# Fewer spilled chunks in the first pass and half-size products for four chunks of the second pass, with the buffers, banks and semaphores that go with them

A Trainium2 kernel in raw Bass, reviewed for correctness before it was run.

## The reference

~~~python
import numpy as np
import jax
import jax.numpy as jnp
def _softmax(x, axis=-1):
    return jax.nn.softmax(x, axis=axis)
def _gelu(x):
    return jax.nn.gelu(x, approximate=True)
def _silu(x):
    return jax.nn.silu(x)
def _sigmoid(x):
    return jax.nn.sigmoid(x)
def _layernorm(x, axis=-1, eps=1e-5):
    m = jnp.mean(x, axis=axis, keepdims=True)
    v = jnp.var(x, axis=axis, keepdims=True)
    return (x - m) / jnp.sqrt(v + eps)
def _scatter_add(tgt, idx, src, axis=0):
    return tgt.at[idx].add(src)
def _segment_sum(src, seg, n):
    return jax.ops.segment_sum(src, seg, n)
kernel_name = 'mk_conv_preact_d1_conv_nchw512_05ad7e'
def setup_inputs(seed: int = 0):
    np.random.seed(seed)
    _w = jnp.asarray
    def _rec_inputs():
        import jax
        import jax.numpy as jnp
        _gk = jax.random.key(seed)
        x = -8.268e-05 + 0.9999 * jax.random.normal(jax.random.fold_in(_gk, 1), (32, 512, 56, 56), jnp.float32)
        return x
    x = _rec_inputs()
    def _L0_conv_setup():
        import jax, jax.numpy as jnp
        import numpy as np
        IN_C = 512
        OUT_C = 512
        S = 1
        EPS = 1e-05
        key = jax.random.key(seed)
        k1, k2 = jax.random.split(key)
        x = jax.random.normal(k1, (32, IN_C, 56, 56), dtype=jnp.float32)
        conv = jax.random.normal(k2, (IN_C + (OUT_C - 1) * S, 1, 1), dtype=jnp.float32)
        gamma = jnp.ones((OUT_C,), dtype=jnp.float32)
        beta = jnp.zeros((OUT_C,), dtype=jnp.float32)
        return {'x': x, 'conv': conv, 'gamma': gamma, 'beta': beta}
    _L0_conv_all = _L0_conv_setup()
    _L0_conv_in = {k: v for k, v in _L0_conv_all.items() if k in ('conv', 'gamma', 'beta', )}
    del _L0_conv_all
    return {
        "x": x,
        "L0_conv_conv": _L0_conv_in["conv"],
        "L0_conv_gamma": _L0_conv_in["gamma"],
        "L0_conv_beta": _L0_conv_in["beta"],
    }
def reference(x, L0_conv_conv, L0_conv_gamma, L0_conv_beta):
    import jax
    import jax.numpy as jnp
    def _L0_conv_ref(x, conv, gamma, beta):
        import jax, jax.numpy as jnp
        import numpy as np
        IN_C = 512
        OUT_C = 512
        S = 1
        EPS = 1e-05
        idx = jnp.arange(IN_C)[None, :] + S * jnp.arange(OUT_C)[:, None]
        kernel = conv[:, 0, 0][idx]
        out = jnp.einsum('bchw,oc->bohw', x, kernel)
        mean = jnp.mean(out, axis=(0, 2, 3), keepdims=True)
        var = jnp.var(out, axis=(0, 2, 3), keepdims=True)
        out = (out - mean) * jax.lax.rsqrt(var + EPS)
        out = out * gamma[None, :, None, None] + beta[None, :, None, None]
        return jax.nn.relu(out)
    def _gn(v, G=32, eps=1e-5):
        B_, C_, H_, W_ = v.shape
        g = v.reshape(B_, G, C_ // G, H_, W_)
        m = jnp.mean(g, axis=(2, 3, 4), keepdims=True)
        s = jnp.var(g, axis=(2, 3, 4), keepdims=True)
        return ((g - m) / jnp.sqrt(s + eps)).reshape(v.shape)
    def _ln_c(v, eps=1e-6):
        m = jnp.mean(v, axis=1, keepdims=True)
        s = jnp.var(v, axis=1, keepdims=True)
        return (v - m) / jnp.sqrt(s + eps)
    def _ln_t(v, eps=1e-5):
        m = jnp.mean(v, axis=-1, keepdims=True)
        s = jnp.var(v, axis=-1, keepdims=True)
        return (v - m) / jnp.sqrt(s + eps)
    def _to_tokens(v):
        B_, C_, H_, W_ = v.shape
        return v.reshape(B_, C_, H_ * W_).transpose(0, 2, 1)
    def _from_tokens(t, like):
        B_, C_, H_, W_ = like.shape
        return t.transpose(0, 2, 1).reshape(B_, C_, H_, W_)
    x = x + _L0_conv_ref(_gn(x), L0_conv_conv, L0_conv_gamma, L0_conv_beta)
    return x
_drawn_inputs = setup_inputs
def setup_inputs(seed=0):
    import zlib
    import numpy as np
    out = dict(_drawn_inputs(seed))
    spreads = {'L0_conv_gamma': (1.0, 0.2), 'L0_conv_beta': (0.0, 0.1)}
    factors = {}
    for name, (base, spread) in spreads.items():
        noise = np.random.default_rng([zlib.crc32(name.encode()), seed]).standard_normal(out[name].shape)
        drawn = base * np.exp(spread * noise) if base else spread * noise
        out[name] = jnp.asarray(drawn.astype(out[name].dtype))
    for name, factor in factors.items():
        out[name] = (out[name] * factor).astype(out[name].dtype)
    return out
~~~

## The kernel before

This version passed the check below.

~~~python
from contextlib import ExitStack
import numpy as np
import concourse.bass as bass
from concourse import mybir
F32 = mybir.dt.float32
F16 = mybir.dt.float16
ALU = mybir.AluOpType
ACT = mybir.ActivationFunctionType
AX_X = mybir.AxisListType.X
P = 128
GROUPS = 32
GN_EPS = 1e-5
BN_EPS = 1e-5
G_SCALE = 64.0
W_MAX = 1024.0
SPILLED = (2, 4, 6, 9, 11, 13)
THREE = (0, 2, 3, 4, 6, 7, 9, 10, 11, 13)
STORE_LAG = 4
def conv_block_kernel(nc, x, conv, gamma, beta, group_avg, out):
    B, C, S = x.shape
    CT = C // P
    NCH = 7
    N = S // NCH
    PAIRS = B // 2
    U = 2 * NCH
    WCOLS = (2 * CT - 1) * P
    DCOLS = (CT - 1) * P
    NBANK = 7
    TAPS = conv.shape[0]
    NSP = len(SPILLED)
    FORMED = [l for l in range(U) if l not in SPILLED]
    NF = len(FORMED)
    assert NF % 2 == 0 and FORMED[:2] == [0, 1]
    NT = len(THREE)
    CH = CT // 2
    YS = 3
    YT = NSP // YS
    SPLITS = 3
    assert NSP % YS == 0 and NT % 2 == 0 and set(SPILLED) <= set(THREE)
    BLOCKS = []
    for l in range(U):
        if l in THREE:
            BLOCKS += [(l, "both", 0), (l, "both", 1), (l, "low", 0), (l, "high", 0), (l, "low", 1), (l, "high", 1)]
        else:
            BLOCKS += [(l, "whole", ot) for ot in range(CT)]
    NB = len(BLOCKS)
    FIRST = [min(b for b in range(NB) if BLOCKS[b][0] == l) for l in range(U)] + [NB]
    SUMS = [(0, "low", 0), (2, "high", 0), (1, "low", 1), (3, "high", 1)]
    RESULTS = []
    for l in range(U):
        if l in SPILLED:
            RESULTS.append((l, 0))
        else:
            r = FORMED.index(l) - 2
            RESULTS.append((FORMED[r], 0) if r >= 0 else (FORMED[r + NF], -1))
    PLACE = {l: q + (U if offset else 0) for q, (l, offset) in enumerate(RESULTS)}
    RELEASE = [PLACE[FORMED[r - 2]] + 1 - 2 - (U if r < 2 else 0) for r in range(NF)]
    pairs = "(j h) (t p) s -> j h p t s"
    x_v = x.rearrange(pairs, h=2, p=P)
    out_v = out.rearrange(pairs, h=2, p=P)
    y_scratch = nc.dram_tensor("y_scratch", (PAIRS, NSP, P, CT * N), F32, kind="Internal").ap()
    y_v = y_scratch.rearrange("j i p (t s) -> j i p t s", t=CT)
    hankel_src = bass.AP(conv.tensor, 0, [[1, P], [1, WCOLS]])
    conv_rows = bass.AP(conv.tensor, 0, [[0, P], [1, TAPS]])
    with ExitStack() as ctx:
        def sb(name, shape, dt=F32):
            return ctx.enter_context(nc.sbuf_tensor(name, shape, dt))
        def sem(name):
            return ctx.enter_context(nc.semaphore(name))
        xbuf = sb("xbuf", [P, 2, CT, S])
        split = sb("split", [P, SPLITS, 2, CT + CH, N], F16)
        y_sb = sb("y_sb", [P, YS, CT, N])
        work = sb("work", [P, 4 * CT * N])
        hankel = work[:, 0:WCOLS]
        diffs = work[:, WCOLS:WCOLS + 2 * DCOLS].rearrange("p (a u) -> p a u", a=2)
        taps = work[:, WCOLS + 2 * DCOLS:WCOLS + 2 * DCOLS + TAPS]
        chunks = work[:, :].rearrange("p (i t n) -> p i t n", i=4, t=CT)
        y_tmp = chunks[:, 0]
        both_sb = chunks[:, 1].rearrange("p (a t) n -> p a t n", a=2)
        x_sum = chunks[:, 2].rearrange("p (a t) n -> p a t n", a=2)
        g2 = chunks[:, 0:2]
        r2 = chunks[:, 2:4]
        w_hi = sb("w_hi", [P, WCOLS], F16)
        w_lo = sb("w_lo", [P, WCOLS], F16)
        d_hi = sb("d_hi", [P, 2, DCOLS], F16)
        d_lo = sb("d_lo", [P, 2, DCOLS], F16)
        gavg = sb("gavg", [P, P])
        gam = sb("gam", [P, CT])
        bet = sb("bet", [P, CT])
        w_scale = sb("w_scale", [P, 4])
        x_stats = sb("x_stats", [P, 2, CT, NCH, 6])
        x_mv = sb("x_mv", [P, CT, 2])
        g_mean = sb("g_mean", [P, CT])
        dev = sb("dev", [P, CT])
        dev2 = sb("dev2", [P, CT])
        g_e = sb("g_e", [P, CT])
        g_var = sb("g_var", [P, CT])
        g_std = sb("g_std", [P, CT])
        g_r = sb("g_r", [P, CT])
        g_t = sb("g_t", [P, CT])
        coef = sb("coef", [P, 2, 2, CT])
        coef_all = sb("coef_all", [P, B, 2, CT])
        y_stats = sb("y_stats", [P, CT, NCH, 6])
        y_mv = sb("y_mv", [P, CT, B, 2])
        y_mv1 = sb("y_mv1", [P, CT, 2])
        fence = sb("fence", [P, 1])
        m_stats = sb("m_stats", [P, CT, 6])
        m_mv = sb("m_mv", [P, CT, 2])
        v_sum = sb("v_sum", [P, CT])
        b_var = sb("b_var", [P, CT])
        b_std = sb("b_std", [P, CT])
        b_r = sb("b_r", [P, CT])
        b_t = sb("b_t", [P, CT])
        bn_a = sb("bn_a", [P, CT])
        bn_b = sb("bn_b", [P, CT])
        banks = [ctx.enter_context(nc.psum_tensor(f"y_ps{i}", [P, 512], F32)) for i in range(NBANK)]
        stat_ps = ctx.enter_context(nc.psum_tensor("stat_ps", [P, 512], F32))
        banks2 = banks + [stat_ps]
        conv_in = sem("conv_in")
        const_in = sem("const_in")
        x_in = [[sem(f"x_in_{h}_{k}") for k in range(NCH)] for h in range(2)]
        w_ready = sem("w_ready")
        mv_ready = sem("mv_ready")
        gm_ready = sem("gm_ready")
        ge_ready = sem("ge_ready")
        gv_ready = sem("gv_ready")
        var_ready = sem("var_ready")
        std_ready = sem("std_ready")
        coef_ready = sem("coef_ready")
        g_ready = sem("g_ready")
        hi_ready = sem("hi_ready")
        lo_ready = sem("lo_ready")
        lo1_ready = sem("lo1_ready")
        x_sum_ready = sem("x_sum_ready")
        sum_hi_ready = sem("sum_hi_ready")
        sum_lo_ready = sem("sum_lo_ready")
        y_done = sem("y_done")
        both_moved = sem("both_moved")
        y_summed = sem("y_summed")
        y_counted = sem("y_counted")
        y_out = [sem(f"y_out_{i}") for i in range(YS)]
        dve_link = sem("dve_link")
        bvar_ready = sem("bvar_ready")
        bstd_ready = sem("bstd_ready")
        bn_ready = sem("bn_ready")
        y_back = [sem(f"y_back_{i}") for i in range(YS)]
        coef2_ready = sem("coef2_ready")
        g2_ready = sem("g2_ready")
        hi2_ready = sem("hi2_ready")
        lo2_ready = sem("lo2_ready")
        y2_done = sem("y2_done")
        relu_ready = sem("relu_ready")
        spill_link = sem("spill_link")
        sum_ready = sem("sum_ready")
        out_done = [sem(f"out_done_{i}") for i in range(U)]
        block = ctx.enter_context(nc.Block())
        def cols(k):
            return slice(k * N, (k + 1) * N)
        @block.sync
        def _(sp):
            sp.dma_start(taps, conv_rows).then_inc(conv_in, 16)
            sp.dma_start(hankel, hankel_src).then_inc(conv_in, 16)
            sp.dma_start(gavg[:, :], group_avg).then_inc(const_in, 16)
            with nc.allow_non_contiguous_dma(reason="two vectors of 512 values"):
                sp.dma_start(gam[:, :], gamma.rearrange("(t p) -> p t", p=P)).then_inc(const_in, 16)
                sp.dma_start(bet[:, :], beta.rearrange("(t p) -> p t", p=P)).then_inc(const_in, 16)
            def at(view, i, base):
                return view[base] if type(i) is int else view[base:][i]
            def chunk(view, i, base, l):
                return at(view, i, base)[l // NCH][:, :, cols(l % NCH)]
            def load_x(i, base, l):
                h, k = l // NCH, l % NCH
                sp.dma_start(xbuf[:, h, :, cols(k)], chunk(x_v, i, base, l)).then_inc(x_in[h][k], 16)
            def store_y(i, base, l):
                spill = SPILLED.index(l)
                slot = spill % YS
                sp.wait_ge(y_summed, CT * (NT * (i + base) + THREE.index(l) + 1))
                sp.dma_start(at(y_v, i, base)[spill], y_sb[:, slot]).then_inc(y_out[slot], 16)
            for l in range(U):
                load_x(0, 0, l)
            def pair(i, base, first=False, last=False):
                for l in range(U):
                    lagged = (l - 2) % U
                    if lagged in SPILLED and not (first and l < 2):
                        store_y(i, base + (l - 2) // U, lagged)
                    sp.wait_ge(lo_ready, U * (i + base) + l + 1)
                    sp.wait_ge(lo1_ready, U * (i + base) + l + 1)
                    load_x(i, 0 if last else base + 1, l)
            pair(0, 0, first=True)
            with sp.Fori(0, PAIRS - 2) as i:
                pair(i, 1)
            pair(0, PAIRS - 1, last=True)
            for l in range(U - 2, U):
                if l in SPILLED:
                    store_y(0, PAIRS - 1, l)
            def load_y(i, base, spill):
                sp.dma_start(y_sb[:, spill % YS], at(y_v, i, base)[spill]).then_inc(y_back[spill % YS], 16)
            for slot in range(YS):
                sp.wait_ge(y_out[slot], 16 * YT * PAIRS)
                sp.wait_ge(y_counted, CT * (U * (PAIRS - 1) + SPILLED[NSP - YS + slot] + 1))
                load_y(0, 0, slot)
            def store_out(i, base, q):
                l, offset = RESULTS[q]
                sp.wait_ge(sum_ready, U * (i + base) - 2 + q + 1)
                sp.dma_start(chunk(out_v, i, base + offset, l),
                             xbuf[:, l // NCH, :, cols(l % NCH)]).then_inc(out_done[l], 16)
            def reload_x(i, base, l):
                sp.wait_ge(out_done[l], 16 * (i + base))
                load_x(i, base, l)
            def pair2(i, base, first=False, last=False):
                for q in range(U):
                    if first and q < 2:
                        continue
                    store_out(i, base, q)
                    if RESULTS[q][0] in SPILLED:
                        spill = SPILLED.index(RESULTS[q][0]) + YS
                        if spill < NSP:
                            load_y(i, base, spill)
                        elif not last:
                            load_y(i, base + 1, spill - NSP)
                    if q >= STORE_LAG and not (first and q < STORE_LAG + 2):
                        l, offset = RESULTS[q - STORE_LAG]
                        if not (last and offset == 0):
                            reload_x(i, base + offset + 1, l)
                    if q < STORE_LAG and not first:
                        l, offset = RESULTS[q - STORE_LAG + U]
                        reload_x(i, base + offset, l)
            pair2(0, 0, first=True)
            with sp.Fori(0, PAIRS - 2) as i:
                pair2(i, 1)
            pair2(0, PAIRS - 1, last=True)
            for q in range(2):
                store_out(0, PAIRS, q)
            for l in range(U):
                sp.wait_ge(out_done[l], 16 * PAIRS)
        @block.vector
        def _(dve):
            v = nc.vector
            links = [0, 0]
            def link(ins):
                links[1] += 1
                ins.then_inc(dve_link, 1)
                dve.wait_ge(dve_link, links[0] + links[1])
            def count_x(j, l):
                h, k = l // NCH, l % NCH
                dve.wait_ge(x_in[h][k], 16 * (j + 1))
                for ct in range(CT):
                    last = v.bn_stats(x_stats[:, h, ct, k, :], xbuf[:, h, ct, cols(k)])
                return last
            def pass_wait(source):
                v.tensor_copy(fence[:, :], source)
            def channel_moments(h):
                pass_wait(x_stats[:, h, 0, NCH - 1, 0:1])
                for ct in range(CT):
                    last = v.bn_aggr(x_mv[:, ct, :], x_stats[:, h, ct, :, :].rearrange("p k s -> p (k s)"))
                last.then_inc(mv_ready, 1)
            def second_moments(image):
                dve.wait_ge(gm_ready, image + 1)
                link(v.tensor_copy(g_mean[:, :], stat_ps[:, 0:CT]))
                link(v.tensor_tensor(dev[:, :], x_mv[:, :, 0], g_mean[:, :], ALU.subtract))
                link(v.tensor_tensor(dev2[:, :], dev[:, :], dev[:, :], ALU.mult))
                v.tensor_tensor(g_e[:, :], x_mv[:, :, 1], dev2[:, :], ALU.add).then_inc(ge_ready, 1)
            def variance(image):
                dve.wait_ge(gv_ready, image + 1)
                v.tensor_scalar(g_var[:, :], stat_ps[:, CT:2 * CT], GN_EPS, None, ALU.add).then_inc(var_ready, 1)
            def newton(r, t, var, std):
                link(v.reciprocal(r, std))
                link(v.tensor_tensor(t, r, r, ALU.mult))
                link(v.tensor_tensor(t, t, var, ALU.mult))
                link(v.tensor_scalar(t, t, -0.5, 1.5, ALU.mult, ALU.add))
            def coefficients(image, h):
                dve.wait_ge(std_ready, image + 1)
                newton(g_r[:, :], g_t[:, :], g_var[:, :], g_std[:, :])
                link(v.scalar_tensor_tensor(coef[:, h, 0, :], g_r[:, :], G_SCALE, g_t[:, :], ALU.mult, ALU.mult))
                link(v.scalar_tensor_tensor(coef[:, h, 1, :], g_mean[:, :], -1.0, coef[:, h, 0, :],
                                            ALU.mult, ALU.mult))
                v.tensor_copy(coef_all[:, image], coef[:, h]).then_inc(coef_ready, 1)
            def make_lo(h, k, place, n):
                dve.wait_ge(hi_ready, n + 1)
                v.tensor_tensor(split[:, place, 1, 0:CH], xbuf[:, h, 0:CH, cols(k)], split[:, place, 0, 0:CH],
                                ALU.subtract).then_inc(lo_ready, 1)
            def sum_y(j, l, first):
                t = THREE.index(l)
                y = y_sb[:, SPILLED.index(l) % YS] if l in SPILLED else y_tmp
                if l in SPILLED and not (first and SPILLED.index(l) < YS):
                    spill = SPILLED.index(l)
                    dve.wait_ge(y_out[spill % YS], 16 * (YT * j + spill // YS))
                for ot, kind, row in SUMS:
                    dve.wait_ge(both_moved, CH * (NT * j + t) + row + 1)
                    block = BLOCKS.index((l, kind, row))
                    dve.wait_ge(y_done, NB * j + block + 1)
                    v.tensor_tensor(y[:, ot, :], banks[block % NBANK][:, 0:N], both_sb[:, t % 2, row, :],
                                    ALU.add).then_inc(y_summed, 1)
            def count_y(j, l):
                if l in THREE:
                    y = y_sb[:, SPILLED.index(l) % YS] if l in SPILLED else y_tmp
                    for place, (ot, _, _) in enumerate(SUMS):
                        dve.wait_ge(y_summed, CT * (NT * j + THREE.index(l)) + place + 1)
                        v.bn_stats(y_stats[:, ot, l % NCH, :], y[:, ot, :]).then_inc(y_counted, 1)
                else:
                    for ot in range(CT):
                        block = FIRST[l] + ot
                        dve.wait_ge(y_done, NB * j + block + 1)
                        v.bn_stats(y_stats[:, ot, l % NCH, :],
                                   banks[block % NBANK][:, 0:N]).then_inc(y_counted, 1)
            def image_moments(image, n):
                dve.wait_ge(y_counted, CT * (n + 1))
                pass_wait(y_stats[:, 0, NCH - 1, 0:1])
                for ot in range(CT):
                    last = v.bn_aggr(y_mv1[:, ot, :], y_stats[:, ot, :, :].rearrange("p k s -> p (k s)"))
                link(last)
                return v.tensor_copy(y_mv[:, :, image, :], y_mv1[:, :, :])
            dve.wait_ge(conv_in, 32)
            link(v.tensor_reduce(w_scale[:, 0:1], taps, AX_X, ALU.max, apply_absolute_value=True))
            link(v.tensor_scalar(w_scale[:, 0:1], w_scale[:, 0:1], 1e-15, 1.0 / W_MAX, ALU.max, ALU.mult))
            link(v.reciprocal(w_scale[:, 1:2], w_scale[:, 0:1]))
            link(v.tensor_scalar(hankel, hankel, w_scale[:, 1:2], None, ALU.mult))
            v.tensor_tensor(diffs[:, 0], hankel[:, 0:DCOLS], hankel[:, CH * P:CH * P + DCOLS], ALU.subtract)
            v.tensor_tensor(diffs[:, 1], hankel[:, CT * P:CT * P + DCOLS], hankel[:, CH * P:CH * P + DCOLS],
                            ALU.subtract)
            link(v.tensor_copy(w_hi[:, :], hankel))
            link(v.tensor_copy(d_hi[:, :, :], diffs))
            v.tensor_tensor(w_lo[:, :], hankel, w_hi[:, :], ALU.subtract)
            v.tensor_tensor(d_lo[:, :, :], diffs, d_hi[:, :, :], ALU.subtract).then_inc(w_ready, 1)
            link(v.tensor_scalar(w_scale[:, 3:4], w_scale[:, 1:2], G_SCALE, None, ALU.mult))
            link(v.tensor_tensor(w_scale[:, 2:3], w_scale[:, 3:4], w_scale[:, 3:4], ALU.mult))
            link(v.tensor_scalar(w_scale[:, 2:3], w_scale[:, 2:3], BN_EPS, None, ALU.mult))
            for l in range(NCH):
                last = count_x(0, l)
            link(last)
            channel_moments(0)
            second_moments(0)
            variance(0)
            coefficients(0, 0)
            links[0], links[1] = links[0] + links[1], 0
            prologue_links = links[0] - 1
            AHEAD = 11
            LAST = (NCH - 1 - AHEAD) % NCH
            PER_IMAGE = 1 + 3 + 4 + 2 + 1
            def pair(j, first=False, last=False):
                for l in range(U):
                    h, k = l // NCH, l % NCH
                    n = U * j + l
                    image = 2 * j + h
                    if k == 0:
                        links[0], links[1] = prologue_links + PER_IMAGE * image, int(first and h == 0)
                    counted = range(l + AHEAD, l + AHEAD + 1)
                    if first and l <= LAST:
                        left = U - NCH + 1
                        counted = range(NCH + left * l // (LAST + 1), NCH + left * (l + 1) // (LAST + 1))
                    for c in counted:
                        if not (last and c >= U):
                            stats = count_x(j + c // U, c % U)
                            if c % NCH == NCH - 1:
                                link(stats)
                                channel_moments(c % U // NCH)
                    make_lo(h, k, l % SPLITS, n)
                    ahead = not (last and h == 1)
                    behind = (l - 2) % U
                    if behind in THREE and not (first and l < 2):
                        sum_y(j + (l - 2) // U, behind, first and l >= 2)
                    if not (first and l < 2):
                        count_y(j + (l - 2) // U, behind)
                    if ahead and k == LAST + 1:
                        second_moments(image + 1)
                    if ahead and k == LAST + 2:
                        variance(image + 1)
                    if ahead and k == LAST + 3:
                        coefficients(image + 1, 1 - h)
                        assert links[1] == PER_IMAGE
                    if k == 1 and not (first and h == 0):
                        image_moments(image - 1, n - 2)
            pair(0, first=True)
            with dve.Fori(1, PAIRS - 1) as j:
                pair(j)
            pair(PAIRS - 1, last=True)
            for l in range(U - 2, U):
                if l in THREE:
                    sum_y(PAIRS - 1, l, False)
                count_y(PAIRS - 1, l)
            links[0], links[1] = prologue_links + PER_IMAGE * (B - 1) + 1, 0
            link(image_moments(B - 1, U * PAIRS - 1))
            for ot in range(CT):
                last = v.bn_stats(m_stats[:, ot, :], y_mv[:, ot, :, 0])
            link(last)
            for ot in range(CT):
                v.bn_aggr(m_mv[:, ot, :], m_stats[:, ot, :])
            link(v.tensor_reduce(v_sum[:, :], y_mv[:, :, :, 1], AX_X, ALU.add))
            link(v.scalar_tensor_tensor(b_var[:, :], v_sum[:, :], 1.0 / B, m_mv[:, :, 1], ALU.mult, ALU.add))
            v.tensor_scalar(b_var[:, :], b_var[:, :], w_scale[:, 2:3], None, ALU.add).then_inc(bvar_ready, 1)
            def batch_coefficients():
                dve.wait_ge(bstd_ready, 1)
                newton(b_r[:, :], b_t[:, :], b_var[:, :], b_std[:, :])
                dve.wait_ge(const_in, 48)
                link(v.tensor_tensor(b_r[:, :], b_r[:, :], b_t[:, :], ALU.mult))
                link(v.tensor_tensor(bn_a[:, :], b_r[:, :], gam[:, :], ALU.mult))
                link(v.tensor_tensor(b_t[:, :], m_mv[:, :, 0], bn_a[:, :], ALU.mult))
                link(v.tensor_tensor(bn_b[:, :], bet[:, :], b_t[:, :], ALU.subtract))
                v.tensor_copy(fence[:, :], bn_b[:, 0:1]).then_inc(bn_ready, 1)
            def make_lo2(r, parity):
                dve.wait_ge(hi2_ready, r + 1)
                v.tensor_tensor(split[:, parity, 1, 0:CT], g2[:, parity], split[:, parity, 0, 0:CT],
                                ALU.subtract).then_inc(lo2_ready, 1)
            def add_formed(j, l):
                h, k, r = l // NCH, l % NCH, FORMED.index(l)
                dve.wait_ge(relu_ready, CT * (NF * j + r + 1))
                v.tensor_tensor(xbuf[:, h, :, cols(k)], xbuf[:, h, :, cols(k)], r2[:, r % 2],
                                ALU.add).then_inc(sum_ready, 1)
            def add_spilled(j, l):
                h, k, spill = l // NCH, l % NCH, SPILLED.index(l)
                slot = spill % YS
                dve.wait_ge(y_back[slot], 16 * (YT * j + spill // YS + 1))
                for ct in range(CT):
                    last = v.tensor_scalar(y_sb[:, slot, ct, :], y_sb[:, slot, ct, :], bn_a[:, ct:ct + 1],
                                           bn_b[:, ct:ct + 1], ALU.mult, ALU.add)
                last.then_inc(spill_link, 1)
                dve.wait_ge(spill_link, NSP * j + spill + 1)
                dve.wait_ge(x_in[h][k], 16 * (PAIRS + j + 1))
                v.scalar_tensor_tensor(xbuf[:, h, :, cols(k)], y_sb[:, slot], 0.0, xbuf[:, h, :, cols(k)],
                                       ALU.max, ALU.add).then_inc(sum_ready, 1)
            def pair2(j, first=False):
                for l in range(U):
                    done, offset = RESULTS[l]
                    if l in SPILLED:
                        add_spilled(j, l)
                        continue
                    r = FORMED.index(l)
                    if not (first and r < 2):
                        add_formed(j + offset, done)
                    make_lo2(NF * j + r, r % 2)
                    if first and r == 0:
                        batch_coefficients()
            pair2(0, first=True)
            with dve.Fori(1, PAIRS) as j:
                pair2(j)
            for l in FORMED[-2:]:
                add_formed(PAIRS - 1, l)
        @block.gpsimd
        def _(pool):
            p = nc.gpsimd
            def pair(j, first=False):
                for l in range(U):
                    h, k, n = l // NCH, l % NCH, U * j + l
                    if l in THREE:
                        t = THREE.index(l)
                        pool.wait_ge(g_ready, n + 1)
                        if not (first and t < 2):
                            pool.wait_ge(sum_hi_ready, NT * j + t - 1)
                        p.tensor_tensor(x_sum[:, t % 2], xbuf[:, h, 0:CH, cols(k)], xbuf[:, h, CH:, cols(k)],
                                        ALU.add).then_inc(x_sum_ready, 1)
                        pool.wait_ge(sum_hi_ready, NT * j + t + 1)
                        p.tensor_tensor(split[:, l % SPLITS, 1, CT:], x_sum[:, t % 2],
                                        split[:, l % SPLITS, 0, CT:], ALU.subtract).then_inc(sum_lo_ready, 1)
                    pool.wait_ge(hi_ready, n + 1)
                    p.tensor_tensor(split[:, l % SPLITS, 1, CH:CT], xbuf[:, h, CH:, cols(k)],
                                    split[:, l % SPLITS, 0, CH:CT], ALU.subtract).then_inc(lo1_ready, 1)
            pool.wait_ge(w_ready, 1)
            pair(0, first=True)
            with pool.Fori(1, PAIRS) as j:
                pair(j)
        @block.scalar
        def _(act):
            a = nc.scalar
            def std(image):
                act.wait_ge(var_ready, image + 1)
                a.activation(g_std[:, :], g_var[:, :], ACT.Sqrt).then_inc(std_ready, 1)
            def normalise(j, l):
                h, k = l // NCH, l % NCH
                if k == 0:
                    act.wait_ge(coef_ready, 2 * j + h + 1)
                for ct in range(CT):
                    last = a.activation(xbuf[:, h, ct, cols(k)], xbuf[:, h, ct, cols(k)], ACT.Identity,
                                        bias=coef[:, h, 1, ct:ct + 1], scale=coef[:, h, 0, ct:ct + 1])
                last.then_inc(g_ready, 1)
            def make_hi(j, l, first):
                h, k, n = l // NCH, l % NCH, U * j + l
                if l in THREE:
                    act.wait_ge(x_sum_ready, NT * j + THREE.index(l) + 1)
                if l >= SPLITS:
                    act.wait_ge(y_done, NB * j + FIRST[l - SPLITS + 1])
                elif not first:
                    before = max(c for c in range(U) if c % SPLITS == l)
                    act.wait_ge(y_done, NB * (j - 1) + FIRST[before + 1])
                if l in THREE:
                    a.copy(split[:, l % SPLITS, 0, CT:], x_sum[:, THREE.index(l) % 2]).then_inc(sum_hi_ready, 1)
                act.wait_ge(g_ready, n + 1)
                a.copy(split[:, l % SPLITS, 0, 0:CT], xbuf[:, h, :, cols(k)]).then_inc(hi_ready, 1)
            def move_both(j, l, reused):
                t = THREE.index(l)
                if reused:
                    act.wait_ge(y_summed, CT * (NT * j + t - 1))
                for row in range(CH):
                    block = BLOCKS.index((l, "both", row))
                    act.wait_ge(y_done, NB * j + block + 1)
                    a.copy(both_sb[:, t % 2, row, :], banks[block % NBANK][:, 0:N]).then_inc(both_moved, 1)
            std(0)
            normalise(0, 0)
            def pair(j, first=False, last=False):
                for l in range(U):
                    if (l - 2) % U in THREE and not (first and l < 2):
                        move_both(j + (l - 2) // U, (l - 2) % U, not (first and THREE.index((l - 2) % U) < 2))
                    make_hi(j, l, first)
                    ahead = not (last and l >= NCH)
                    if l % NCH == 5 and ahead:
                        std(2 * j + l // NCH + 1)
                    if not (last and l == U - 1):
                        normalise(j + (l + 1) // U, (l + 1) % U)
            pair(0, first=True)
            with act.Fori(1, PAIRS - 1) as j:
                pair(j)
            pair(PAIRS - 1, last=True)
            for l in range(U - 2, U):
                if l in THREE:
                    move_both(PAIRS - 1, l, True)
            def fetch_coefficients(image, h):
                a.copy(coef[:, h], coef_all[:, image]).then_inc(coef2_ready, 1)
            def normalise2(j, l):
                h, k, r = l // NCH, l % NCH, FORMED.index(l)
                act.wait_ge(x_in[h][k], 16 * (PAIRS + j + 1))
                for ct in range(CT):
                    last = a.activation(g2[:, r % 2, ct, :], xbuf[:, h, ct, cols(k)], ACT.Identity,
                                        bias=coef[:, h, 1, ct:ct + 1], scale=coef[:, h, 0, ct:ct + 1])
                last.then_inc(g2_ready, 1)
            def make_hi2(n, parity, early):
                act.wait_ge(g2_ready, n + 1)
                if not early:
                    act.wait_ge(y2_done, CT * (n - 1))
                a.copy(split[:, parity, 0, 0:CT], g2[:, parity]).then_inc(hi2_ready, 1)
            def relu(j, l, early):
                r = FORMED.index(l)
                n = NF * j + r
                if not early:
                    act.wait_ge(sum_ready, U * j + RELEASE[r])
                for ot in range(CT):
                    block = CT * r + ot
                    act.wait_ge(y2_done, CT * n + ot + 1)
                    a.activation(r2[:, r % 2, ot, :], banks2[block % len(banks2)][:, 0:N], ACT.Relu,
                                 bias=bn_b[:, ot:ot + 1], scale=bn_a[:, ot:ot + 1]).then_inc(relu_ready, 1)
            def pair2(j, first=False):
                for l in FORMED:
                    h, r = l // NCH, FORMED.index(l)
                    if r == 0 or FORMED[r - 1] // NCH != h:
                        fetch_coefficients(2 * j + h, h)
                        act.wait_ge(coef2_ready, 2 * j + h + 1)
                    n = NF * j + r
                    if not (first and r < 2):
                        act.wait_ge(lo2_ready, n - 1)
                    normalise2(j, l)
                    if first and r == 2:
                        act.wait_ge(bn_ready, 1)
                    if not (first and r < 2):
                        done, offset = RESULTS[l]
                        relu(j + offset, done, first and r < 4)
                    make_hi2(n, r % 2, first and r < 2)
                    if first and r == 0:
                        act.wait_ge(bvar_ready, 1)
                        a.activation(b_std[:, :], b_var[:, :], ACT.Sqrt).then_inc(bstd_ready, 1)
            act.wait_ge(y_done, NB * PAIRS)
            act.wait_ge(y_counted, CT * U * PAIRS)
            pair2(0, first=True)
            with act.Fori(1, PAIRS) as j:
                pair2(j)
            for l in FORMED[-2:]:
                relu(PAIRS - 1, l, False)
        @block.tensor
        def _(pe):
            t = nc.tensor
            def group_means(image):
                pe.wait_ge(mv_ready, image + 1)
                t.matmul(stat_ps[:, 0:CT], gavg[:, :], x_mv[:, :, 0], start=True, stop=True).then_inc(gm_ready, 1)
            def group_variances(image):
                pe.wait_ge(ge_ready, image + 1)
                t.matmul(stat_ps[:, CT:2 * CT], gavg[:, :], g_e[:, :], start=True, stop=True).then_inc(gv_ready, 1)
            def form(ps, parity, ot):
                for ct in range(CT):
                    tile = slice((ct + ot) * P, (ct + ot + 1) * P)
                    hi, lo = split[:, parity, 0, ct, :], split[:, parity, 1, ct, :]
                    t.matmul(ps, w_hi[:, tile], hi, start=(ct == 0), stop=False)
                    t.matmul(ps, w_hi[:, tile], lo, start=False, stop=False)
                    last = t.matmul(ps, w_lo[:, tile], hi, start=False, stop=(ct == CT - 1))
                return last
            def form_half(ps, parity, kind, row):
                if kind == "both":
                    base, w = CT, [(w[:, CH * P:]) for w in (w_hi, w_lo)]
                else:
                    side = int(kind == "high")
                    base, w = side * CH, [w[:, side] for w in (d_hi, d_lo)]
                for c in range(CH):
                    tile = slice((c + row) * P, (c + row + 1) * P)
                    hi, lo = split[:, parity, 0, base + c, :], split[:, parity, 1, base + c, :]
                    t.matmul(ps, w[0][:, tile], hi, start=(c == 0), stop=False)
                    t.matmul(ps, w[0][:, tile], lo, start=False, stop=False)
                    last = t.matmul(ps, w[1][:, tile], hi, start=False, stop=(c == CH - 1))
                return last
            def products(j, l, first):
                pe.wait_ge(lo_ready, U * j + l + 1)
                pe.wait_ge(lo1_ready, U * j + l + 1)
                if l in THREE:
                    pe.wait_ge(sum_lo_ready, NT * j + THREE.index(l) + 1)
                for block in range(FIRST[l], FIRST[l + 1]):
                    earlier = [b for b in range(block) if b % NBANK == block % NBANK]
                    before = [b for b in range(NB) if b % NBANK == block % NBANK]
                    if earlier:
                        bank_free(j, earlier[-1])
                    elif not first:
                        bank_free(j - 1, before[-1])
                    _, kind, row = BLOCKS[block]
                    ps = banks[block % NBANK][:, 0:N]
                    place = l % SPLITS
                    mm = form(ps, place, row) if kind == "whole" else form_half(ps, place, kind, row)
                    mm.then_inc(y_done, 1)
            def bank_free(j, block):
                l, kind, row = BLOCKS[block]
                if kind == "whole":
                    pe.wait_ge(y_counted, CT * (U * j + l) + row + 1)
                elif kind == "both":
                    pe.wait_ge(both_moved, CH * (NT * j + THREE.index(l)) + row + 1)
                else:
                    place = [(kind, row) == (k, r) for _, k, r in SUMS].index(True)
                    pe.wait_ge(y_summed, CT * (NT * j + THREE.index(l)) + place + 1)
            def products2(r, n, early):
                pe.wait_ge(lo2_ready, n + 1)
                for ot in range(CT):
                    block = CT * r + ot
                    if not (early and block < len(banks2)):
                        pe.wait_ge(relu_ready, CT * n + ot + 1 - len(banks2))
                    form(banks2[block % len(banks2)][:, 0:N], r % 2, ot).then_inc(y2_done, 1)
            pe.wait_ge(const_in, 48)
            group_means(0)
            group_variances(0)
            pe.wait_ge(w_ready, 1)
            def pair(j, first=False, last=False):
                for l in range(U):
                    h, k = l // NCH, l % NCH
                    if k == 2 and not (last and h == 1):
                        group_means(2 * j + h + 1)
                    if k == 3 and not (last and h == 1):
                        group_variances(2 * j + h + 1)
                    products(j, l, first)
            pair(0, first=True)
            with pe.Fori(1, PAIRS - 1) as j:
                pair(j)
            pair(PAIRS - 1, last=True)
            pe.wait_ge(y_counted, CT * U * PAIRS)
            def pair2(j, first=False):
                for r in range(NF):
                    products2(r, NF * j + r, first)
            pair2(0, first=True)
            with pe.Fori(1, PAIRS) as j:
                pair2(j)
def kernel(x, L0_conv_conv, L0_conv_gamma, L0_conv_beta):
    import concourse.bacc as bacc
    from concourse.bass_utils import run_bass_kernel_spmd
    B, C, H, W = x.shape
    members = C // GROUPS
    group_avg = np.kron(np.eye(P // members), np.full((members, members), 1.0 / members)).astype(np.float32)
    arrays = {
        "x": np.ascontiguousarray(x).reshape(B, C, H * W),
        "conv": np.ascontiguousarray(L0_conv_conv).reshape(-1),
        "gamma": np.ascontiguousarray(L0_conv_gamma),
        "beta": np.ascontiguousarray(L0_conv_beta),
        "group_avg": group_avg,
    }
    nc = bacc.Bacc("TRN2", target_bir_lowering=False, num_devices=1)
    aps = [nc.dram_tensor(n, a.shape, F32, kind="ExternalInput").ap() for n, a in arrays.items()]
    out = nc.dram_tensor("out", (B, C, H * W), F32, kind="ExternalOutput").ap()
    conv_block_kernel(nc, *aps, out)
    r = run_bass_kernel_spmd(nc, [arrays], core_ids=[0])
    return r.results[0]["out"].reshape(B, C, H, W)
~~~

## The change

The change lowers DRAM spill traffic by storing four chunks per image pair instead of six, so ten chunks are formed again in the second pass. To pay for the extra products, four of those ten use the "both / low / high" scheme, which needs six half-size blocks instead of four full ones. Pool forms the sum operand and its low part. ScalarE applies the batch-norm affine to the shared product, and VectorE adds the scaled difference product and then the ReLU and residual. A `y_sb` slot is given up to make room for `x_sum2`.

~~~diff
--- before.py
+++ after.py
@@ -12,10 +12,11 @@
 GN_EPS = 1e-5
 BN_EPS = 1e-5
 G_SCALE = 64.0
 W_MAX = 1024.0
-SPILLED = (2, 4, 6, 9, 11, 13)
+SPILLED = (3, 6, 10, 13)
 THREE = (0, 2, 3, 4, 6, 7, 9, 10, 11, 13)
+THREE2 = (1, 4, 8, 11)
 STORE_LAG = 4
 def conv_block_kernel(nc, x, conv, gamma, beta, group_avg, out):
     B, C, S = x.shape
     CT = C // P
@@ -30,22 +31,29 @@
     NSP = len(SPILLED)
     FORMED = [l for l in range(U) if l not in SPILLED]
     NF = len(FORMED)
     assert NF % 2 == 0 and FORMED[:2] == [0, 1]
-    NT = len(THREE)
+    NT, NT2 = len(THREE), len(THREE2)
     CH = CT // 2
-    YS = 3
+    YS = 2
     YT = NSP // YS
     SPLITS = 3
     assert NSP % YS == 0 and NT % 2 == 0 and set(SPILLED) <= set(THREE)
-    BLOCKS = []
-    for l in range(U):
-        if l in THREE:
-            BLOCKS += [(l, "both", 0), (l, "both", 1), (l, "low", 0), (l, "high", 0), (l, "low", 1), (l, "high", 1)]
-        else:
-            BLOCKS += [(l, "whole", ot) for ot in range(CT)]
+    def blocks_of(chunks, three):
+        blocks = []
+        for l in chunks:
+            if l in three:
+                blocks += [(l, "both", 0), (l, "both", 1), (l, "low", 0), (l, "high", 0), (l, "low", 1),
+                           (l, "high", 1)]
+            else:
+                blocks += [(l, "whole", ot) for ot in range(CT)]
+        first = [[b[0] for b in blocks].index(l) for l in chunks] + [len(blocks)]
+        return blocks, first
+    BLOCKS, FIRST = blocks_of(range(U), THREE)
     NB = len(BLOCKS)
-    FIRST = [min(b for b in range(NB) if BLOCKS[b][0] == l) for l in range(U)] + [NB]
+    BLOCKS2, FIRST2 = blocks_of(FORMED, THREE2)
+    NB2 = len(BLOCKS2)
+    assert NB2 % (NBANK + 1) == 0 and set(THREE2) <= set(FORMED)
     SUMS = [(0, "low", 0), (2, "high", 0), (1, "low", 1), (3, "high", 1)]
     RESULTS = []
     for l in range(U):
         if l in SPILLED:
@@ -69,18 +77,19 @@
             return ctx.enter_context(nc.semaphore(name))
         xbuf = sb("xbuf", [P, 2, CT, S])
         split = sb("split", [P, SPLITS, 2, CT + CH, N], F16)
         y_sb = sb("y_sb", [P, YS, CT, N])
-        work = sb("work", [P, 4 * CT * N])
+        work = sb("work", [P, 5 * CT * N])
         hankel = work[:, 0:WCOLS]
         diffs = work[:, WCOLS:WCOLS + 2 * DCOLS].rearrange("p (a u) -> p a u", a=2)
         taps = work[:, WCOLS + 2 * DCOLS:WCOLS + 2 * DCOLS + TAPS]
-        chunks = work[:, :].rearrange("p (i t n) -> p i t n", i=4, t=CT)
+        chunks = work[:, :].rearrange("p (i t n) -> p i t n", i=5, t=CT)
         y_tmp = chunks[:, 0]
         both_sb = chunks[:, 1].rearrange("p (a t) n -> p a t n", a=2)
         x_sum = chunks[:, 2].rearrange("p (a t) n -> p a t n", a=2)
         g2 = chunks[:, 0:2]
         r2 = chunks[:, 2:4]
+        x_sum2 = chunks[:, 4].rearrange("p (a t) n -> p a t n", a=2)
         w_hi = sb("w_hi", [P, WCOLS], F16)
         w_lo = sb("w_lo", [P, WCOLS], F16)
         d_hi = sb("d_hi", [P, 2, DCOLS], F16)
         d_lo = sb("d_lo", [P, 2, DCOLS], F16)
@@ -148,9 +157,13 @@
         g2_ready = sem("g2_ready")
         hi2_ready = sem("hi2_ready")
         lo2_ready = sem("lo2_ready")
         y2_done = sem("y2_done")
+        x_sum2_ready = sem("x_sum2_ready")
+        sum_hi2_ready = sem("sum_hi2_ready")
+        sum_lo2_ready = sem("sum_lo2_ready")
         relu_ready = sem("relu_ready")
+        bn_summed = sem("bn_summed")
         spill_link = sem("spill_link")
         sum_ready = sem("sum_ready")
         out_done = [sem(f"out_done_{i}") for i in range(U)]
         block = ctx.enter_context(nc.Block())
@@ -284,8 +297,10 @@
                 y = y_sb[:, SPILLED.index(l) % YS] if l in SPILLED else y_tmp
                 if l in SPILLED and not (first and SPILLED.index(l) < YS):
                     spill = SPILLED.index(l)
                     dve.wait_ge(y_out[spill % YS], 16 * (YT * j + spill // YS))
+                if l not in SPILLED and not (first and l == 0):
+                    dve.wait_ge(y_counted, CT * (U * j + l))
                 for ot, kind, row in SUMS:
                     dve.wait_ge(both_moved, CH * (NT * j + t) + row + 1)
                     block = BLOCKS.index((l, kind, row))
                     dve.wait_ge(y_done, NB * j + block + 1)
@@ -402,11 +417,22 @@
                 v.tensor_tensor(split[:, parity, 1, 0:CT], g2[:, parity], split[:, parity, 0, 0:CT],
                                 ALU.subtract).then_inc(lo2_ready, 1)
             def add_formed(j, l):
                 h, k, r = l // NCH, l % NCH, FORMED.index(l)
-                dve.wait_ge(relu_ready, CT * (NF * j + r + 1))
-                v.tensor_tensor(xbuf[:, h, :, cols(k)], xbuf[:, h, :, cols(k)], r2[:, r % 2],
-                                ALU.add).then_inc(sum_ready, 1)
+                xk = xbuf[:, h, :, cols(k)]
+                if l not in THREE2:
+                    dve.wait_ge(relu_ready, CT * (NF * j + r + 1))
+                    v.tensor_tensor(xk, xk, r2[:, r % 2], ALU.add).then_inc(sum_ready, 1)
+                    return
+                for place, (ot, kind, row) in enumerate(SUMS):
+                    block = BLOCKS2.index((l, kind, row))
+                    dve.wait_ge(relu_ready, CT * (NF * j + r) + place + 1)
+                    dve.wait_ge(y2_done, NB2 * j + block + 1)
+                    v.scalar_tensor_tensor(r2[:, r % 2, ot, :], banks2[block % len(banks2)][:, 0:N],
+                                           bn_a[:, ot:ot + 1], r2[:, r % 2, ot, :],
+                                           ALU.mult, ALU.add).then_inc(bn_summed, 1)
+                dve.wait_ge(bn_summed, CT * (NT2 * j + THREE2.index(l) + 1))
+                v.scalar_tensor_tensor(xk, r2[:, r % 2], 0.0, xk, ALU.max, ALU.add).then_inc(sum_ready, 1)
             def add_spilled(j, l):
                 h, k, spill = l // NCH, l % NCH, SPILLED.index(l)
                 slot = spill % YS
                 dve.wait_ge(y_back[slot], 16 * (YT * j + spill // YS + 1))
@@ -457,8 +483,22 @@
             pool.wait_ge(w_ready, 1)
             pair(0, first=True)
             with pool.Fori(1, PAIRS) as j:
                 pair(j)
+            def pair2(j, first=False):
+                for l in THREE2:
+                    r, t = FORMED.index(l), THREE2.index(l)
+                    pool.wait_ge(g2_ready, NF * j + r + 1)
+                    if not (first and t < 2):
+                        pool.wait_ge(sum_hi2_ready, NT2 * j + t - 1)
+                    p.tensor_tensor(x_sum2[:, t % 2], g2[:, r % 2, 0:CH], g2[:, r % 2, CH:],
+                                    ALU.add).then_inc(x_sum2_ready, 1)
+                    pool.wait_ge(sum_hi2_ready, NT2 * j + t + 1)
+                    p.tensor_tensor(split[:, r % 2, 1, CT:], x_sum2[:, t % 2], split[:, r % 2, 0, CT:],
+                                    ALU.subtract).then_inc(sum_lo2_ready, 1)
+            pair2(0, first=True)
+            with pool.Fori(1, PAIRS) as j:
+                pair2(j)
         @block.scalar
         def _(act):
             a = nc.scalar
             def std(image):
@@ -520,22 +560,31 @@
                 for ct in range(CT):
                     last = a.activation(g2[:, r % 2, ct, :], xbuf[:, h, ct, cols(k)], ACT.Identity,
                                         bias=coef[:, h, 1, ct:ct + 1], scale=coef[:, h, 0, ct:ct + 1])
                 last.then_inc(g2_ready, 1)
-            def make_hi2(n, parity, early):
-                act.wait_ge(g2_ready, n + 1)
-                if not early:
-                    act.wait_ge(y2_done, CT * (n - 1))
-                a.copy(split[:, parity, 0, 0:CT], g2[:, parity]).then_inc(hi2_ready, 1)
+            def make_hi2(j, l, first):
+                r = FORMED.index(l)
+                if l in THREE2:
+                    act.wait_ge(x_sum2_ready, NT2 * j + THREE2.index(l) + 1)
+                if r >= 2:
+                    act.wait_ge(y2_done, NB2 * j + FIRST2[r - 1])
+                elif not first:
+                    act.wait_ge(y2_done, NB2 * (j - 1) + FIRST2[r - 1 + NF])
+                if l in THREE2:
+                    a.copy(split[:, r % 2, 0, CT:], x_sum2[:, THREE2.index(l) % 2]).then_inc(sum_hi2_ready, 1)
+                act.wait_ge(g2_ready, NF * j + r + 1)
+                a.copy(split[:, r % 2, 0, 0:CT], g2[:, r % 2]).then_inc(hi2_ready, 1)
             def relu(j, l, early):
                 r = FORMED.index(l)
-                n = NF * j + r
                 if not early:
                     act.wait_ge(sum_ready, U * j + RELEASE[r])
-                for ot in range(CT):
-                    block = CT * r + ot
-                    act.wait_ge(y2_done, CT * n + ot + 1)
-                    a.activation(r2[:, r % 2, ot, :], banks2[block % len(banks2)][:, 0:N], ACT.Relu,
+                if l in THREE2:
+                    tiles, func = [(ot, BLOCKS2.index((l, "both", row))) for ot, _, row in SUMS], ACT.Identity
+                else:
+                    tiles, func = [(ot, BLOCKS2.index((l, "whole", ot))) for ot in range(CT)], ACT.Relu
+                for ot, block in tiles:
+                    act.wait_ge(y2_done, NB2 * j + block + 1)
+                    a.activation(r2[:, r % 2, ot, :], banks2[block % len(banks2)][:, 0:N], func,
                                  bias=bn_b[:, ot:ot + 1], scale=bn_a[:, ot:ot + 1]).then_inc(relu_ready, 1)
             def pair2(j, first=False):
                 for l in FORMED:
                     h, r = l // NCH, FORMED.index(l)
@@ -550,9 +599,9 @@
                         act.wait_ge(bn_ready, 1)
                     if not (first and r < 2):
                         done, offset = RESULTS[l]
                         relu(j + offset, done, first and r < 4)
-                    make_hi2(n, r % 2, first and r < 2)
+                    make_hi2(j, l, first)
                     if first and r == 0:
                         act.wait_ge(bvar_ready, 1)
                         a.activation(b_std[:, :], b_var[:, :], ACT.Sqrt).then_inc(bstd_ready, 1)
             act.wait_ge(y_done, NB * PAIRS)
@@ -570,25 +619,25 @@
                 t.matmul(stat_ps[:, 0:CT], gavg[:, :], x_mv[:, :, 0], start=True, stop=True).then_inc(gm_ready, 1)
             def group_variances(image):
                 pe.wait_ge(ge_ready, image + 1)
                 t.matmul(stat_ps[:, CT:2 * CT], gavg[:, :], g_e[:, :], start=True, stop=True).then_inc(gv_ready, 1)
-            def form(ps, parity, ot):
+            def form(ps, place, ot):
                 for ct in range(CT):
                     tile = slice((ct + ot) * P, (ct + ot + 1) * P)
-                    hi, lo = split[:, parity, 0, ct, :], split[:, parity, 1, ct, :]
+                    hi, lo = split[:, place, 0, ct, :], split[:, place, 1, ct, :]
                     t.matmul(ps, w_hi[:, tile], hi, start=(ct == 0), stop=False)
                     t.matmul(ps, w_hi[:, tile], lo, start=False, stop=False)
                     last = t.matmul(ps, w_lo[:, tile], hi, start=False, stop=(ct == CT - 1))
                 return last
-            def form_half(ps, parity, kind, row):
+            def form_half(ps, place, kind, row):
                 if kind == "both":
                     base, w = CT, [(w[:, CH * P:]) for w in (w_hi, w_lo)]
                 else:
                     side = int(kind == "high")
                     base, w = side * CH, [w[:, side] for w in (d_hi, d_lo)]
                 for c in range(CH):
                     tile = slice((c + row) * P, (c + row + 1) * P)
-                    hi, lo = split[:, parity, 0, base + c, :], split[:, parity, 1, base + c, :]
+                    hi, lo = split[:, place, 0, base + c, :], split[:, place, 1, base + c, :]
                     t.matmul(ps, w[0][:, tile], hi, start=(c == 0), stop=False)
                     t.matmul(ps, w[0][:, tile], lo, start=False, stop=False)
                     last = t.matmul(ps, w[1][:, tile], hi, start=False, stop=(c == CH - 1))
                 return last
@@ -617,15 +666,31 @@
                     pe.wait_ge(both_moved, CH * (NT * j + THREE.index(l)) + row + 1)
                 else:
                     place = [(kind, row) == (k, r) for _, k, r in SUMS].index(True)
                     pe.wait_ge(y_summed, CT * (NT * j + THREE.index(l)) + place + 1)
-            def products2(r, n, early):
-                pe.wait_ge(lo2_ready, n + 1)
-                for ot in range(CT):
-                    block = CT * r + ot
-                    if not (early and block < len(banks2)):
-                        pe.wait_ge(relu_ready, CT * n + ot + 1 - len(banks2))
-                    form(banks2[block % len(banks2)][:, 0:N], r % 2, ot).then_inc(y2_done, 1)
+            def products2(j, r, first):
+                pe.wait_ge(lo2_ready, NF * j + r + 1)
+                if FORMED[r] in THREE2:
+                    pe.wait_ge(sum_lo2_ready, NT2 * j + THREE2.index(FORMED[r]) + 1)
+                for block in range(FIRST2[r], FIRST2[r + 1]):
+                    if block >= len(banks2):
+                        bank2_free(j, block - len(banks2))
+                    elif not first:
+                        bank2_free(j - 1, block - len(banks2) + NB2)
+                    _, kind, row = BLOCKS2[block]
+                    ps = banks2[block % len(banks2)][:, 0:N]
+                    mm = form(ps, r % 2, row) if kind == "whole" else form_half(ps, r % 2, kind, row)
+                    mm.then_inc(y2_done, 1)
+            def bank2_free(j, block):
+                l, kind, row = BLOCKS2[block]
+                tiles = CT * (NF * j + FORMED.index(l))
+                if kind == "whole":
+                    pe.wait_ge(relu_ready, tiles + row + 1)
+                elif kind == "both":
+                    pe.wait_ge(relu_ready, tiles + 1 + max(p for p, s in enumerate(SUMS) if s[2] == row))
+                else:
+                    place = [(kind, row) == (k, r) for _, k, r in SUMS].index(True)
+                    pe.wait_ge(bn_summed, CT * (NT2 * j + THREE2.index(l)) + place + 1)
             pe.wait_ge(const_in, 48)
             group_means(0)
             group_variances(0)
             pe.wait_ge(w_ready, 1)
@@ -643,9 +708,9 @@
             pair(PAIRS - 1, last=True)
             pe.wait_ge(y_counted, CT * U * PAIRS)
             def pair2(j, first=False):
                 for r in range(NF):
-                    products2(r, NF * j + r, first)
+                    products2(j, r, first)
             pair2(0, first=True)
             with pe.Fori(1, PAIRS) as j:
                 pair2(j)
 def kernel(x, L0_conv_conv, L0_conv_gamma, L0_conv_beta):
~~~

## The check

The check is the build for the chip, then a run in the instruction-level simulator with its race detector on. The run must end, and the outputs must be finite and agree with the reference within bounds. The ways it can end:

A. it passes
B. a data race: two accesses to the same memory (SBUF, PSUM or DRAM) that nothing orders, a PSUM bank conflict among them
C. a semaphore race: a wait that different increments can meet, or an increment or clear that is not ordered with a wait and can change what the wait sees
D. deadlock or hang: instructions wait on each other for ever, whether the build finds the cycle, the simulator stops, or the run times out
E. NaN or inf turns up in an output or on the way
F. wrong values: finite, but they differ from the reference by more than the check allows
G. a read of memory that was never written or still holds another tile's data, or an access out of bounds
H. the build refuses the kernel: no space, an operand or instruction that the hardware rules do not allow, or a check of the builder such as low-precision accumulation
I. the chip stops the program with an error

## The review, before the run

**Space and shapes.** `y_sb` loses one slot of 4·448·4 = 7168 bytes per partition and `work` gains the same, so the SBUF total is unchanged. `x_sum2` is chunk 4, columns 7168 and up. The prologue's Hankel data ends at column 2687 and the other views use chunks 0 to 3. `FORMED` = 0,1,2,4,5,7,8,9,11,12, so NF = 10. `BLOCKS2` has 4·6 + 6·4 = 48 entries, a multiple of 8, and `FIRST2` = 0,4,10,14,20,24,28,34,38,44,48.

**First pass, `y_tmp`.** It now serves chunks 0,2,4,7,9,11, closer together than before. `dve.wait_ge(y_counted, CT * (U * j + l))` covers every `bn_stats` through chunk l-1, all earlier in VectorE's program. It orders the reuse and cannot block.

**First pass, `y_sb`.** Slot 0 serves chunks 3 and 10; slot 1 serves 6 and 13.
- Store against overwrite: `16 * (YT * j + spill // YS)` equals the earlier stores on that slot. Only one store per slot is in flight.
- `bn_stats` against overwrite: `image_moments` at l=8 waits through chunk 6, and at l=1 through the previous pair's chunk 13. Each precedes the reuse it protects.
- Reload: slots start after `16 * YT * PAIRS` and after the counts of chunks 10 and 13.

**Second pass, result order.** `RESULTS` runs 11⁻,12⁻,0,3,1,2,6,4,5,7,10,8,9,13 (⁻ means previous pair). `RELEASE` is -1,0,1,3,4,6,7,8,10,11, which matches `sum_ready` = U·j − 2 + q + 1. Reloads lag by four results. Chunks 8, 9, 11 and 12 arrive at sync steps 1, 2, 4 and 5, before use.

**PSUM banks, the place deserving least trust.** Block b reuses the bank of b−8. "both" row 0 is read at places 0 and 1, so it is free at `tiles + 2`; row 1 at `tiles + 4`. "low" and "high" are free at their `bn_summed` place. Blocks 0–3 of a new pair follow blocks 40–43 (chunk 11's differences); 4–7 follow 44–47 (chunk 12). Each block has one reading engine, so ScalarE and VectorE do not meet in a bank. The first pair starts after `y_counted` is complete.

**Deadlock.** Block 12 (r2) needs `relu` of r1, issued at ScalarE step 3. That needs only blocks 4 and 5 and VectorE work of step 1. Blocks 42–43 (r8) need `relu` of r7 at step 9, which needs blocks 34–37. Blocks 36 and 37 need r6's "both" rows, moved at step 8. No two THREE2 entries are adjacent in r (1,3,6,8), so PE never waits for differences of chunk r−1. Every dependency points backwards.

**`split`, `g2`, `x_sum2`.** `make_hi2` waits `FIRST2[r - 1]`, the end of chunk r−2; on wrap it uses entries 9 and 10. Pool's low part follows `sum_hi2_ready`, hence that wait. ScalarE waits `x_sum2_ready` before it can overwrite `g2`. For x_sum2(t), Pool's wait `NT2 * j + t - 1` covers ScalarE's read at t−2. Pool's own read at t−2 precedes x_sum2(t−1), which it has already waited for through ScalarE. Four is even, so parities hold across trips.

**`r2`.** ScalarE writes in `SUMS` order and increments `relu_ready` four times as before. VectorE waits place by place, then waits all four `bn_summed` before reading `r2` whole. The next writer waits on `sum_ready`.

**Arithmetic.** y0 = T2(x0+x2) + T3(x1+x3) + (T0−T2)x0 + (T1−T3)x1, and the other rows match. Bias is added once, through Identity; ReLU comes after the sum. fp16 ranges are those already used in the first pass.

**Operands.** `scalar_tensor_tensor` has one PSUM input, one SBUF input and a [P,1] scalar, which VectorE allows (at most one PSUM tensor input, the Trainium skill, "PSUM — Partial Sum Buffer"). Pool touches only SBUF. Each new semaphore has one incrementing engine.

Chances: A 88%, B 4%, C 1%, D 3%, E 0.5%, F 2%, G 0.5%, H 1%, I 0%.
Forecast: A.

## The result

The version passed the check.

## An earlier try

An earlier version of this change failed with a data race:

~~~text
RaceCondition: Single-core race (core 0)
WRITE(work) without proper synchronization with prior op READ(work) which is DVE instruction #3356, but this WRITE is only synchronized with DVE instructions through #3355.
Prior Instruction I-2263 : DVE BNStats wait:S[y_summed]>=621 out=[dt.float32@y_stats_set:[[168, 128], [1, 6]]] in=[dt.float32@work_set:[[8960, 128], [1, 448]]]  update:S[y_counted]++1
Current Instruction I-2284 : DVE TensorTensor wait:S[y_done]>=1191 out=[dt.float32@work_set:[[8960, 128], [1, 448]]] in=[dt.float32@y_ps1_set:[[512, 128], [1, 448]], dt.float32@work_set+1792:[[8960, 128], [1, 448]]] op=AluOpType.add  update:S[y_summed]++1
~~~

From that version to this one:

~~~diff
--- before.py
+++ after.py
@@ -298,6 +298,8 @@
                 if l in SPILLED and not (first and SPILLED.index(l) < YS):
                     spill = SPILLED.index(l)
                     dve.wait_ge(y_out[spill % YS], 16 * (YT * j + spill // YS))
+                if l not in SPILLED and not (first and l == 0):
+                    dve.wait_ge(y_counted, CT * (U * j + l))
                 for ot, kind, row in SUMS:
                     dve.wait_ge(both_moved, CH * (NT * j + t) + row + 1)
                     block = BLOCKS.index((l, kind, row))
~~~

## Which parts matter

Each of these was run through the same check:

- the change without its part at lines 406 to 537 (from `dve.wait_ge(relu_ready, CT * (NF * j + r + 1))`) of the kernel before: was refused by the build ("IndexError: index 2 for dimension 1 is out of range [0, 2) for [128, 2, 4, 448]. Note bass does not support negative indexing. /   line 476, in conv_block_kernel: @block.scalar /   line 575, in _: pair2(0, first=True)")

## Why

**The reuse of `y_tmp` in the first pass decides the case.** With `SPILLED = (3, 6, 10, 13)`, the chunks that sum into `y_tmp` are 0, 2, 4, 7, 9 and 11. Before the change they were 0, 3, 7 and 10.

The race report of the earlier try can be read exactly.
- The prior read waits `S[y_summed]>=621`, and 621 = 4·(10·15 + 5) + 1. That is pair 15, `THREE` index 5, place 0, so it is chunk 7's first `bn_stats` on `y_tmp`.
- The write waits `S[y_done]>=1191`, and 1191 = 76·15 + 50 + 1. Block 50 is ("low", 0) of chunk 9, in bank 50 % 7 = 1, which matches `y_ps1`.

So chunk 9's sum overwrites `y_tmp` while nothing shows that chunk 7's statistics have read it.

Both are VectorE instructions in program order, and the detector still wants a completion wait. "Only synchronized with DVE instructions through #3355" fits the last sum of chunk 7, the VectorE instruction just before the read #3356, which `count_y` waits for at its fourth place.

The other reuses have an incidental fence. Either a spilled chunk lies between them, whose `count_y` waits on `y_summed` of later VectorE instructions, or a `link` does. For 7 to 9 only chunk 8 lies between, and its `count_y` waits on `y_done`, which TensorE increments. In most pairs the links of `second_moments` at l = 10 cover it. `ahead = not (last and h == 1)` removes them in the last pair, where the race was reported. The old order was safe because chunk 9 was spilled and stood between 7 and 10.

The fix is `dve.wait_ge(y_counted, CT * (U * j + l))`. For chunk 9 of pair 15 it waits for 4·(210 + 9) = 876, the last count of chunk 8. Those instructions come earlier in VectorE's program, so it cannot hang. With `l + 1` VectorE would wait for statistics it issues only afterwards (not run).

**PSUM banks in the second pass.** Block b reuses the bank of block b − 8. A "both" bank is read twice by ScalarE, and `bank2_free` takes the larger place, `max(p for p, s in enumerate(SUMS) if s[2] == row)`: `tiles + 2` for row 0 and `tiles + 4` for row 1. Using `row + 1` there would release row 0 after its first read (not run). Difference banks are released by `bn_summed`, which VectorE raises after reading them.

**`split` and `g2`.** `make_hi2` waits for `FIRST2[r - 1]`, the end of chunk r − 2; on wrap, entries 9 and 10 name the previous pair's last two chunks. `products2` waits for `sum_lo2_ready`, so TensorE's completion also covers Pool's read of the high part. ScalarE waits for `x_sum2_ready` before it can come round to `g2` again.

**Arithmetic.** Row 0 gives T2(x0+x2) + T3(x1+x3) + (T0−T2)x0 + (T1−T3)x1. `ACT.Identity` adds the bias once, and the max with 0.0 comes after the sum.

**What is not settled.** The run without lines 406 to 537 stops at build. The old `make_hi2(n, parity, early)` is then called as `make_hi2(j, l, first)`, so `parity` is l, and l = 2 indexes `g2` outside its two places. This shows that definition and call belong together. It tests none of the new waits or the arithmetic. No run removes a second-pass wait, so their necessity rests on reading the code.

## On a chip

The pass shows ordering and values in the simulator; no chip run or timing is shown. The Trainium skill ("PSUM — Partial Sum Buffer") says two engines on one bank and quadrant at once raise a collision error and spoil data, so on a chip the second pass rests on the `relu_ready`, `bn_summed` and `y2_done` waits in the code. Whether four chunks fewer to spill and reload per two pairs pays for the extra products was not run.

## The review in hindsight

The forecast of A was right. The deciding step was the first ordering risk listed: `y_tmp` serves chunks "closer together than before", and the `y_counted` wait covers the statistics through chunk l-1 and cannot block. The earlier try failed for lack of exactly that wait.

The review did not ask where the wait is needed. Comparing the incidental fences would have shown that chunk 7 to chunk 9 in the last pair is the one reuse without any, because `ahead` switches off the links of `second_moments` there. This did not affect the forecast. The second-pass counts (`RELEASE`, `FIRST2`, the bank release places) agree with the code, though only the passing run as a whole supports them.

## What to carry to other kernels

When a change alters which trips share a scratch buffer, list the uses again in order and name, for each neighbouring pair, the wait that orders the last read before the next write. Program order on one engine did not satisfy the race detector here, even for a read followed by a write. Check the peeled first and last trips separately, because a fence that another step supplies by accident may be switched off there. A wait on the engine's own count must name work issued earlier in that engine's program.
